# A change to a kernel

A Trainium2 kernel in raw Bass. Each change is traced through the code before it is run; then its result is given, and at the end why.

## The inputs

The reference program's inputs, by name, type and shape:

~~~text
x: float32 [64, 128, 256]
adj: float32 [64, 128, 128]
L0_gnn_Wq: float32 [256, 256]
L0_gnn_bq: float32 [256]
L0_gnn_Wk: float32 [256, 256]
L0_gnn_bk: float32 [256]
L0_gnn_Wv: float32 [256, 256]
L0_gnn_bv: float32 [256]
L0_gnn_Wo: float32 [256, 256]
L0_gnn_bo: float32 [256]
L0_gnn_g1: float32 [256]
L0_gnn_b1: float32 [256]
L0_gnn_g2: float32 [256]
L0_gnn_b2: float32 [256]
L0_gnn_Wf1: float32 [256, 1024]
L0_gnn_bf1: float32 [1024]
L0_gnn_Wf2: float32 [1024, 256]
L0_gnn_bf2: float32 [256]
L1_gnn_W1: float32 [256, 256]
L1_gnn_a_src1: float32 [8, 32]
L1_gnn_a_dst1: float32 [8, 32]
L1_gnn_g1: float32 [256]
L1_gnn_b1: float32 [256]
L1_gnn_W2: float32 [256, 256]
L1_gnn_a_src2: float32 [1, 256]
L1_gnn_a_dst2: float32 [1, 256]
L1_gnn_g2: float32 [256]
L1_gnn_b2: float32 [256]
~~~

## The kernel

This version passes the check below. Parts that the changes do not touch are left out, as marked.

~~~python
from contextlib import ExitStack
import concourse.bass as bass
from concourse import mybir
F32 = mybir.dt.float32
F32R = mybir.dt.float32r
ALU = mybir.AluOpType
ACT = mybir.ActivationFunctionType
AX = mybir.AxisListType.X
P = 128
D = 256
KT = D // P
G = 4
W4 = G * P
H = 8
HD = D // H
HA = HD + 1
FF = 4 * D
FT = FF // P
LOGIT_SCALE = HD ** -0.5
LOG_3_4 = -0.2876820724517809
EXP_LIMIT = 66.0
AVW = 96
ROWS = 40
TROW = 96
def wait_for(eng, sem, value):
    if isinstance(value, int) and value <= 0:
        return
    eng.wait_ge(sem, value)
def build(nc, x, adj, wq, bq, wk, bk, wv, bv, wo, bo, g1, b1, g2, b2, wf1, bf1, wf2, bf2,
          w1, as1, ad1, lg1, lb1, w2, as2, ad2, lg2, lb2, out):
    NG = x.shape[0]
    NC = NG // G
    assert x.shape[1:] == (P, D) and NC >= 4 and NC % 2 == 0
    ctx = ExitStack()
    with ctx:
        def sb(name, shape, dt=F32):
            return ctx.enter_context(nc.sbuf_tensor(name, shape, dt))
        def sem(name):
            return ctx.enter_context(nc.semaphore(name))
# ... lines 40 to 43 left out
        adj_in = [sb(f"adj_in{r}", [P, G, P]) for r in range(2)]
        ident = sb("ident", [P, P])
        neg_half = sb("neg_half", [P, G])
        zero_g = sb("zero_g", [P, G])
# ... lines 48 to 56 stand in the diff
        bcol = sb("bcol", [P, 14])
        sel = sb("sel", [P, H, P], F32R)
        sel_d = sb("sel_d", [P, P])
        sgn = sb("sgn", [ROWS, 1])
# ... lines 61 to 64 left out
        mv = sb("mv", [P, G, 2])
        ve = sb("ve", [P, G])
        rstd = sb("rstd", [P, G])
        neg_mr = sb("neg_mr", [P, G])
# ... lines 69 to 75 stand in the diff
            at = [base]
            def alloc(name, shape, dt=F32):
                t = nc.alloc_sbuf_tensor_at(name, shape, dt, offset=at[0])
                n = 4
                for d in shape[1:]:
                    n *= d
                at[0] += (n + 31) // 32 * 32
                assert at[0] <= limit, name
                return t
# ... lines 85 to 91 stand in the diff
        scaled = {"wf1": o("wf1_g", [P, KT, FF]), "w1": o("w1_g", [P, KT, D]), "w2": o("w2_g", [P, KT, D])}
        prod = o("prod", [P, KT, D])
        wa = o("wa", [P, 2, 2, KT, H])
        wag = o("wag", [P, 2, 2, KT, H])
        wst = o("wst", [P, 2, KT, P])
        wc = o("wc", [P, 2, KT, ROWS])
        grp = o("grp", [ROWS, 16])
        bv_col = o("bv_col", [P, KT])
# ... lines 100 to 115 stand in the diff
        o = overlay(base_of_region, base_of_region + REGION)
        gh = o("gh", [P, FT, W4], F32R)
        gl = o("gl", [P, FT, W4], F32R)
        gf = [o(f"gf{r}", [P, W4]) for r in range(2)]
# ... lines 120 to 128 left out
        pp = [o(f"pp{r}", [P, G, P]) for r in range(2)]
        o_sb = o("o_sb", [P, G, H * HA])
        atc = o("atc", [P, G, D])
        crec = o("crec", [P, G, H])
# ... lines 133 to 146 stand in the diff
        setup_dve = sem("setup_dve")
        setup_pe = sem("setup_pe")
        setup_act = sem("setup_act")
        setup_pool = sem("setup_pool")
        s_clear = sem("s_clear")
        x_in = [sem("x_in0"), sem("x_in1")]
        adj_ld = [sem("adj_ld0"), sem("adj_ld1")]
        ln_st, ln_mv, ln_ve, ln_rs, ln_xn, ln_t, ln_xh, ln_xl = (
            sem(n) for n in ("ln_st", "ln_mv", "ln_ve", "ln_rs", "ln_xn", "ln_t", "ln_xh", "ln_xl"))
        ln_mr = sem("ln_mr")
# ... lines 157 to 167 stand in the diff
        b_h, b_gh, b_gl, b_o, b_x = (sem(n) for n in ("b_h", "b_gh", "b_gl", "b_o", "b_x"))
        c_gt, c_st_done, c_rows, c_rb, c_bqt, c_bq, c_h, c_hb, c_one, c_zero = (
            sem(n) for n in ("c_gt", "c_st_done", "c_rows", "c_rb", "c_bqt", "c_bq", "c_h", "c_hb", "c_one", "c_zero"))
        c_rp, c_lo = sem("c_rp"), sem("c_lo")
        c_bc, c_pp, c_o, c_ev, c_rec, c_att, c_x = (sem(n) for n in ("c_bc", "c_pp", "c_o", "c_ev", "c_rec", "c_att", "c_x"))
        d_bc, d_pp, d_o, d_rec, d_y = (sem(n) for n in ("d_bc", "d_pp", "d_o", "d_rec", "d_y"))
        y_out = [sem("y_out0"), sem("y_out1")]
# ... lines 175 to 180 stand in the diff
            for i in range(2):
                step(i, 0, i)
            with eng.Fori(1, n // 2 - 1) as t:
                step(t * 2, t, 0)
# ... lines 185 to 190 left out
        setup_at = {}
# ... lines 192 to 195 left out
        def _(dve):
            def stats(c, i, g):
                dve.bn_stats(st[:, g, :], xs(i, g)).then_inc(ln_st, 1)
# ... lines 199 to 201 left out
            def normalise(c, i, graphs=range(G)):
                dve.wait_ge(ln_rs, c + 1)
                wait_for(dve, ln_t, c * KT)
                for g in graphs:
                    dve.tensor_scalar(xn[:, g, :], xs(i, g), mv[:, g, 0:1], rstd[:, g:g + 1],
                                      ALU.subtract, ALU.mult).then_inc(ln_xn, 1)
            def ln_lo(c):
                for kt in range(KT):
                    dve.wait_ge(ln_xh, c * KT + kt + 1)
                    dve.tensor_tensor(xl[:, kt, :], F[kt][:], xh[:, kt, :].bitcast(F32), ALU.subtract).then_inc(ln_xl, 1)
            steps = [0]
            def done(ins):
                steps[0] += 1
                ins.then_inc(setup_dve, 1)
            def settle():
                dve.wait_ge(setup_dve, steps[0])
            def split(name, gain_at):
                hi, lo, w = whl[name][0], whl[name][1], stage[name]
                kts = w.shape[1]
                for kt in range(kts):
                    if gain_at is None:
                        done(dve.tensor_copy(hi[:, kt, :], w[:, kt, :]))
                    else:
                        done(dve.tensor_scalar(hi[:, kt, :], w[:, kt, :], cols[:, gain_at + kt:gain_at + kt + 1], None, ALU.mult))
                settle()
                for kt in range(kts):
                    if gain_at is None:
                        done(dve.tensor_tensor(lo[:, kt, :], w[:, kt, :], hi[:, kt, :].bitcast(F32), ALU.subtract))
                    else:
                        done(dve.scalar_tensor_tensor(out=lo[:, kt, :], in0=w[:, kt, :], scalar=cols[:, gain_at + kt:gain_at + kt + 1],
                                                      in1=hi[:, kt, :].bitcast(F32), op0=ALU.mult, op1=ALU.subtract))
# ... lines 233 to 240 left out
            dve.wait_ge(ln_st, G)
            aggr(0)
            setup_at["constants"] = steps[0]
            normalise(0, 0)
            dve.wait_ge(w_in[3], 16 * len(small_cols))
            dve.wait_ge(w_in[0], 64)
# ... lines 247 to 256 stand in the diff
                    done(dve.tensor_copy(b_wide[n][:], b.unsqueeze(2).to_broadcast([P, KT, P])))
                dve.wait_ge(s_ident, 6)
                done(dve.tensor_reduce(grp[:], ident[0:ROWS, :].rearrange("p (a b) -> p a b", b=8), AX, ALU.add))
                done(dve.tensor_tensor(sel[:], ident[:, 0:H].unsqueeze(2).to_broadcast([P, H, P]),
# ... lines 261 to 272 left out
                for layer, (name, heads, gain_at) in enumerate((("w1", H, 24), ("w2", 1, 28))):
# ... lines 274 to 289 left out
                    hi, lo = whl[f"wst{layer + 1}"]
# ... lines 291 to 294 left out
            def setup_biases():
# ... lines 296 to 300 left out
                done(dve.tensor_copy(c1_bc[:], BK[:, 5, 0:D]))
                done(dve.tensor_copy(c2_bc[:], BK[:, 5, D:2 * D]))
                setup_at["all"] = steps[0]
            def a_ft_out(i, par):
# ... lines 305 to 316 stand in the diff
                dve.wait_ge(a_rs, s + 1)
                dve.reciprocal(rinv[:], rsum[:]).then_inc(a_ri, 1)
                dve.wait_ge(a_ri, s + 1)
# ... lines 320 to 391 stand in the diff
                for f in range(FT):
                    if f == 2:
                        dve.wait_ge(ln_st, (i + CB + 2) * G)
                    dve.wait_ge(b_gh, i * FT + f + 1)
                    dve.tensor_tensor(gl[:, f, :], gf[f % 2][:], gh[:, f, :].bitcast(F32), ALU.subtract).then_inc(b_gl, 1)
                    if f == 0:
                        dve.wait_ge(*((b_x, G) if final else (a_x, (i + 2) * G)))
# ... lines 399 to 441 left out
            def next_stats(i, graphs):
                final = isinstance(i, int) and i == NC - 1
# ... lines 444 to 483 left out
            def c1_step(i, half, par):
                back = not (isinstance(i, int) and i == 0)
# ... lines 486 to 522 left out
            def c2_step(i, half, par):
                back = not (isinstance(i, int) and i == 0)
# ... lines 525 to 538 left out
                prev = (i - 1, half - (1 - par), 1 - par)
# ... lines 540 to 560 left out
        def _(sp):
            def gate(sem, value):
                if isinstance(value, int) and value <= 0:
                    return
                sp.wait_ge(sem, value)
                sp.sem_inc(sp_gates, 1)
            def kp(w):
                return w.rearrange("(k p) n -> p k n", p=P)
            for w, name in ((wq, "wq"), (wk, "wk"), (wv, "wv"), (wo, "wo")):
                sp.dma_start(stage[name][:], kp(w)).then_inc(w_in[0], 16)
            def load_adj(i, half, par):
                sp.dma_start(adj_in[par][:], adj[bass.ds(i * G, G)].rearrange("g p n -> p g n")).then_inc(adj_ld[par], 16)
            def load_a(i, half, par):
# ... lines 574 to 577 left out
                load_adj(i, half, par)
                if isinstance(i, int) and i == 0:
                    sp.wait_ge(w_in[3], 16 * len(small_cols))
                    for w, name in ((w1, "w1"), (w2, "w2")):
# ... lines 582 to 599 stand in the diff
                    sp.wait_ge(setup_pool, setup_pool_steps)
                    sp.wait_ge(setup_pe, 2)
# ... lines 602 to 610 stand in the diff
            def c1_step(i, half, par):
                if not (isinstance(i, int) and i == NC - 1):
                    load_c(i + 1, 1 - par, CC)
            def c2_step(i, half, par):
                if not (isinstance(i, int) and i == NC - 1):
                    load_c(i + 1, 1 - par, CD)
                if not (isinstance(i, int) and i == 0):
                    gate(d_y, i * G)
                    sp.dma_start(out[bass.ds(i * G - G, G)].rearrange("g p d -> p g d"), y_sb[1 - par][:]).then_inc(y_out[1 - par], 16)
# ... lines 620 to 624 left out
            sp.dma_start(out[(NC - 1) * G:NC * G].rearrange("g p d -> p g d"), y_sb[1][:]).then_inc(y_out[1], 16)
            sp.wait_ge(y_out[0], Y_START + 16 * (NC // 2))
            sp.wait_ge(y_out[1], Y_START + 16 * (NC // 2))
        @block.gpsimd
        def _(pool):
            pool.sem_inc(c_att, C_START)
            pool.sem_inc(c_x, C_START)
            pool.memset(ident[:], 0.0).then_inc(s_ident, 1)
            pool.memset(neg_half[:], -0.5).then_inc(s_ident, 1)
            pool.memset(eps_l0[:], 1e-5).then_inc(s_ident, 1)
            pool.memset(eps_l1[:], 1e-6).then_inc(s_ident, 1)
            pool.memset(zero_g[:], 0.0).then_inc(s_ident, 1)
            pool.wait_ge(s_ident, 5)
            pool.affine_select(out=ident[:], in_=ident[:], compare_op=ALU.not_equal, fill=1.0, base=0,
# ... lines 639 to 645 stand in the diff
                    pool.tensor_tensor(xs(i, g), xs(i, g), bias[:], ALU.add).then_inc(signal, 1)
            def setup_gains():
                pool.wait_ge(w_in[2], 32)
                pool.wait_ge(w_in[1], 32)
                for name, gain_at in FF_L1:
                    if gain_at is not None:
                        w = stage[name]
                        pool.tensor_tensor(scaled[name][:], w[:],
                                           cols[:, gain_at:gain_at + KT].unsqueeze(2).to_broadcast([P, KT, w.shape[2]]),
                                           ALU.mult).then_inc(setup_pool, 1)
            def setup_lo():
                pool.wait_ge(setup_pool, 3)
                for n, (name, gain_at) in enumerate(FF_L1):
                    hi, lo = whl[name]
                    pool.wait_ge(setup_act, n + 1)
                    pool.tensor_tensor(lo[:], (stage if gain_at is None else scaled)[name][:],
                                       hi[:].bitcast(F32), ALU.subtract).then_inc(setup_pool, 1)
            def rstd_of(c, eps):
                pool.wait_ge(ln_mv, c * G + G)
# ... lines 665 to 676 stand in the diff
            for first, last in ((CA, NC - 1), (CB, NC - 1), (CC, NC - 1), (CD, NC - 1)):
                def norms(i, half, par, first=first):
                    final = isinstance(i, int) and i == NC - 1
                    if first == CC and not (isinstance(i, int) and i < 2):
                        residual(i - 2)
                    if first == CB:
                        add_bias(i, CB, bf2_bc, b_xb)
                    if first == CD:
                        add_bias(i, CD, c2_bc, d_xb)
# ... lines 686 to 696 stand in the diff
                        add_bias(0, CA, bo_bc, a_xb)
                    if first == CC:
                        rows_lo(i, par)
                        add_bias(i, CC, c1_bc, c_xb)
                def rows_lo(e, par):
                    pool.wait_ge(c_rp, e + 1)
                    pool.tensor_tensor(rp[par][32:40, :], rb[32:40, :], rp[par][32:40, :].bitcast(F32), ALU.subtract).then_inc(c_lo, 1)
                    pool.wait_ge(c_lo, e + 1)
                def residual(i):
                    for g in range(G):
                        pool.wait_ge(c_rec, i + 1)
                        wait_for(pool, c_x, i * G + C_START)
                        pool.tensor_tensor(atc[:, g, :].rearrange("p (h d) -> p h d", d=HD),
                                           o_sb[:, g, :].rearrange("p (h c) -> p h c", c=HA)[:, :, 0:HD],
                                           crec[:, g, :].unsqueeze(2).to_broadcast([P, H, HD]), ALU.mult).then_inc(c_att, 1)
# ... lines 712 to 720 left out
        def _(act):
# ... lines 722 to 727 left out
            for dst, r in ((bo_bc, bo), (bf2_bc, bf2)):
                act.dma_start(dst[:], r.partition_broadcast(P)).then_inc(w_in[4], 16)
            def setup_hi():
                act.wait_ge(setup_pool, 3)
                act.wait_ge(w_in[1], 32)
                for name, gain_at in FF_L1:
                    act.activation(whl[name][0][:], (stage if gain_at is None else scaled)[name][:], ACT.Copy).then_inc(setup_act, 1)
            def ln_hi(c):
                for kt in range(KT):
                    act.wait_ge(ln_t, c * KT + kt + 1)
                    act.activation(xh[:, kt, :], F[kt][:], ACT.Copy).then_inc(ln_xh, 1)
            def a_adj(i, par):
                act.wait_ge(adj_t, i + 1)
                act.activation(ft_sb[par][:].rearrange("p g n -> p (g n)"), F[0][:], ACT.Exp,
                               bias=exp_bias[:, 0:1], scale=2.0).then_inc(a_et, 1)
# ... lines 743 to 808 stand in the diff
                    if f == 0:
                        wait_for(act, b_o, i * G)
                    wait_for(act, b_gl, i * FT + (f - 1))
                    act.activation(gf[f % 2][:], BK[:, f % 4, :], ACT.Gelu, bias=bcol[:, 6 + f:7 + f])
                    act.activation(gh[:, f, :], BK[:, f % 4, :], ACT.Gelu, bias=bcol[:, 6 + f:7 + f]).then_inc(b_gh, 1)
                ln_hi(i + CB + 1)
            act.activation(warm[:], zero_g[:], ACT.Gelu)
# ... lines 816 to 834 stand in the diff
                    ln_hi(c)
                if first == CD and not (isinstance(i, int) and i == 0):
                    d_hb(i - 1, 1 - par, 1)
                act.wait_ge(adj_t, c - NC + 1)
                act.activation(gt_sb[par][:].rearrange("p g n -> p (g n)"), F[0][:], ACT.Exp).then_inc(c_gt, 1)
                if first == CC:
                    act.wait_ge(c_rows, i * 5 + 5)
                    wait_for(act, c_lo, i)
                    act.activation(rb[0:ROWS, :], u_sb[:], ACT.Exp).then_inc(c_rb, 1)
                    act.activation(rp[par][0:ROWS, :], u_sb[:], ACT.Exp).then_inc(c_rp, 1)
# ... lines 845 to 881 left out
        def _(pe):
# ... lines 883 to 886 left out
            def wide(dst, name, at):
                hi, lo = whl[name]
# ... lines 889 to 891 left out
            def tall(dst, name, g, start):
                hi, lo = whl[name]
# ... lines 894 to 899 left out
            def ln_turn(c):
                pe.wait_ge(ln_xn, c * G + G)
                for kt in range(KT):
                    for g in range(G):
                        r = pe.transpose(F[kt][:, g * P:(g + 1) * P], xn[:, g, kt * P:(kt + 1) * P], ident[:])
                    r.then_inc(ln_t, 1)
# ... lines 906 to 930 left out
            def a_proj(i, n):
                wait_for(pe, *(((ln_xl, (i + CA) * KT + 2)), (a_ft, i + 1), (a_qkev, i * 4 + 1), (a_qkev, i * 4 + 2))[n])
                wide(F[(n + 1) % 2][:], ("wq", "wk")[n // 2], (n % 2) * P).then_inc(a_qk, 1)
            def a_vproj(i, g):
                n, e = g // 2, g % 2
                pe.wait_ge(a_qkev, i * 4 + 3 + n)
                r = tall(F[1 - n][:, e * D:(e + 1) * D], "wv", g, e == 0)
                if e == 1:
                    r.then_inc(a_v, 1)
            def adj_turn(c, half, par, first):
                before = {CA: 0, CC: NC // 2, CD: NC}[first]
                pe.wait_ge(adj_ld[par], (half + 1 + before) * 16)
                pe.wait_ge(ln_xl, c * KT + 1)
# ... lines 944 to 1038 stand in the diff
                pe.wait_ge(ln_xl, (i + CB) * KT + 2)
                for f in range(FT):
                    wait_for(pe, b_gh, i * FT + (f - 3))
                    wide(BK[:, f % 4, :], "wf1", f * P).then_inc(b_h, 1)
                ln_turn(i + CB + 1)
                hi, lo = whl["wf2"]
                for g in range(G):
                    dst = BK[:, 4 + g % 2, 0:D]
                    n = slice(g * P, (g + 1) * P)
                    wait_for(pe, b_x, i * G + (g - 1))
                    for f in range(FT):
                        pe.wait_ge(b_gl, i * FT + f + 1)
# ... lines 1051 to 1067 left out
            def c_st(i, first, kt):
                pe.wait_ge(ln_xl, (i + first) * KT + 2)
                hi, lo = whl[("wst1", "wst2")[(first - CC) // NC]]
# ... lines 1071 to 1101 left out
            def c_av(i, par, h):
# ... lines 1103 to 1106 left out
                for g in range(G):
                    if h == 0:
                        wait_for(pe, c_ev, i * G + (g - G + 1))
                    for c in range(4):
                        rows = slice(c * HD, (c + 1) * HD)
# ... lines 1112 to 1115 left out
            def c1_step(i, half, par):
                back = not (isinstance(i, int) and i == 0)
# ... lines 1118 to 1151 left out
            def c2_step(i, half, par):
                back = not (isinstance(i, int) and i == 0)
# ... lines 1154 to 1193 left out
~~~

## The check

Each version is built for the chip and then run in the instruction-level simulator with its race detector on. The run must end, and the outputs must be finite and agree with the reference within bounds. A version can fail by a data race, a semaphore race, a deadlock, NaN or inf, wrong values, a read of memory that it has not written, or a refusal by the build. The simulator fills memory that was never written with NaN and refuses most reads of bytes that still belong to an earlier tile.

## Change 1, to the kernel above

~~~diff
--- before.py
+++ after.py
@@ -48,9 +48,10 @@
         eps_l0 = sb("eps_l0", [P, G])
         eps_l1 = sb("eps_l1", [P, G])
         whl = {}
-        for name, kt, n in (("wq", KT, D), ("wk", KT, D), ("wv", KT, D), ("wo", KT, D), ("wf1", KT, FF),
+        for name, kt, n in (("wq", KT, D), ("wk", KT, D), ("wv", KT, D), ("wf1", KT, FF),
                             ("wf2", FT, D), ("w1", KT, D), ("w2", KT, D), ("wst1", KT, P), ("wst2", KT, P)):
             whl[name] = [sb(f"{name}_{part}", [P, kt, n], F32R) for part in ("hi", "lo")]
+        wo_sb = sb("wo_sb", [P, KT, D])
         bo_bc, bf2_bc, c1_bc, c2_bc = (sb(n, [P, D]) for n in ("bo_bc", "bf2_bc", "c1_bc", "c2_bc"))
         warm = sb("warm", [P, G])
         cols = sb("cols", [P, 40])
@@ -69,7 +70,7 @@
         xn = sb("xn", [P, G, D])
         xh = sb("xh", [P, KT, W4], F32R)
         xl = sb("xl", [P, KT, W4], F32R)
-        REGION = 52 * 1024
+        REGION = 58 * 1024
         base_of_region = (nc.sbuf_base + 31) // 32 * 32
         sb("region", [P, REGION // 4 + 8])
         def overlay(base, limit):
@@ -85,7 +86,7 @@
             return alloc
         o = overlay(base_of_x + NG * D * 2, base_of_x + NG * D * 4)
         stage = {"wq": o("s_wq", [P, KT, D]), "wk": o("s_wk", [P, KT, D]), "wv": o("s_wv", [P, KT, D]),
-                 "wo": o("s_wo", [P, KT, D]), "wf1": o("s_wf1", [P, KT, FF]), "wf2": o("s_wf2", [P, FT, D]),
+                 "wo": wo_sb, "wf1": o("s_wf1", [P, KT, FF]), "wf2": o("s_wf2", [P, FT, D]),
                  "w1": o("s_w1", [P, KT, D]), "w2": o("s_w2", [P, KT, D])}
         a_bc = [o(f"a_bc{n}", [P, D]) for n in range(4)]
         o = overlay(base_of_x + 3 * G * D * 4, base_of_x + NG * D * 2)
@@ -100,16 +101,13 @@
         o = overlay(base_of_region, base_of_region + REGION)
         q_sb = [o(f"q{r}", [P, 2, W4]) for r in range(2)]
         k_sb = [o(f"k{r}", [P, 2, W4]) for r in range(2)]
-        kd_sb = [o(f"kd{r}", [P, 2, 4, P]) for r in range(2)]
-        v_sb = [o(f"v{r}", [P, G * H * HA + AVW - HA]) for r in range(2)]
+        v_sb = [o(f"v{r}", [P, G * H * HA]) for r in range(2)]
         ft_sb = [o(f"ft{r}", [P, G, P]) for r in range(2)]
-        e_sb = o("e_sb", [P, H, P])
-        pt_sb = o("pt_sb", [P, H, P])
+        e_sb = o("e_sb", [P, 2 * H, P])
+        pt_sb = [o(f"pt_sb{r}", [P, 2 * H, P]) for r in range(2)]
         att = o("att", [P, D])
-        ah = o("ah", [P, D], F32R)
-        al = o("al", [P, D], F32R)
-        mx = o("mx", [P, H])
-        nmx = o("nmx", [P, H])
+        att_t = o("att_t", [P, D])
+        nmx = o("nmx", [P, 2 * H])
         rsum = o("rsum", [P, H])
         rinv = o("rinv", [P, H])
         b_wide = [o(f"b_wide{n}", [P, KT, P]) for n in range(3)]
@@ -133,14 +131,14 @@
         y_sb = [o(f"y{r}", [P, G, D]) for r in range(2)]
         F = [psum("F0"), psum("F1")]
         BK = ctx.enter_context(nc.psum_tensor("BK", [P, 6, 512], F32))
-        L_ps = BK[:, 0:2, :].rearrange("p a (h n) -> p (a h) n", n=P)
-        ET_ps = BK[:, 2:4, :].rearrange("p a (h n) -> p (a h) n", n=P)
+        LE = BK[:, 0:4, :].rearrange("p r (q n) -> p r q n", n=P)
         O_ps = BK[:, 4, 0:H * HA].rearrange("p (h c) -> p h c", c=HA)
         D_O = (3, 4, 5, 3)
         def head_out(bank, h):
             return BK[:, bank, h * HA:h * HA + AVW]
         def head_in(t, g, h):
             return t[:, (g * H + h) * HA:(g * H + h) * HA + AVW]
+        AT_ps = BK[:, 4, 0:D]
         WO_ps = BK[:, 5, 0:D]
         w_in = [sem("w_in_qkvo"), sem("w_in_ff"), sem("w_in_l1"), sem("w_in_cols"), sem("w_in_rows")]
         s_ident = sem("s_ident")
@@ -157,11 +155,10 @@
         ln_nm = sem("ln_nm")
         adj_t = sem("adj_t")
         sp_gates = sem("sp_gates")
-        kd_ld = [sem("kd_ld0"), sem("kd_ld1")]
         a_et, a_ft, a_qk, a_qkev, a_v, a_vev = (sem(n) for n in ("a_et", "a_ft", "a_qk", "a_qkev", "a_v", "a_vev"))
-        a_l, a_mx, a_nm, a_e, a_tt, a_pt, a_o, a_rs, a_ri, a_att, a_at, a_ah, a_al, a_wo, a_x = (
-            sem(n) for n in ("a_l", "a_mx", "a_nm", "a_e", "a_tt", "a_pt", "a_o", "a_rs", "a_ri", "a_att",
-                             "a_at", "a_ah", "a_al", "a_wo", "a_x"))
+        a_l, a_nm, a_e, a_tt, a_pt, a_o, a_rs, a_ri, a_att, a_at, a_ac, a_wo, a_x = (
+            sem(n) for n in ("a_l", "a_nm", "a_e", "a_tt", "a_pt", "a_o", "a_rs", "a_ri", "a_att", "a_at", "a_ac",
+                             "a_wo", "a_x"))
         a_xb = sem("a_xb")
         b_xb = sem("b_xb")
         c_xb, d_xb = sem("c_xb"), sem("d_xb")
@@ -175,6 +172,8 @@
         C_START, Y_START = 1, 16
         CA, CB, CC, CD = 0, NC, 2 * NC, 3 * NC
         EPS = {CA: eps_l0, CB: eps_l0, CC: eps_l1, CD: eps_l1}
+        def nm_count(c, first):
+            return c if first == CA else c - (CC - NC)
         def xs(i, g):
             return x_all[:, bass.ds((i * G + g) * D, D)]
         def chunks(eng, step, n=NC):
@@ -247,10 +246,11 @@
             split("wq", 8)
             split("wk", 8)
             split("wv", 8)
-            split("wo", None)
             dve.wait_ge(setup_pe, 1)
             done(dve.tensor_tensor(bcol[:, 0:4], BK[:, 4, 0:4], cols[:, 2:6], ALU.add))
             done(dve.tensor_tensor(bv_col[:], BK[:, 4, 4:6], cols[:, 6:8], ALU.add))
+            settle()
+            done(dve.tensor_scalar(bcol[:, 0:2], bcol[:, 0:2], LOGIT_SCALE, None, ALU.mult))
             setup_at["projections"] = steps[0]
             def setup_rows():
                 for n, b in enumerate((bv_col[:], cols[:, 22:24], cols[:, 26:28])):
@@ -305,12 +305,16 @@
                 dve.wait_ge(a_et, i + 1)
                 f = ft_sb[par][:].rearrange("p g n -> p (g n)")
                 dve.scalar_tensor_tensor(out=f, in0=F[0][:], scalar=1.0 / 3.0, in1=f, op0=ALU.add, op1=ALU.mult).then_inc(a_ft, 1)
-            def a_max(s):
-                dve.wait_ge(a_l, s + 1)
-                dve.tensor_reduce(mx[:], L_ps, AX, ALU.max).then_inc(a_mx, 1)
-                dve.wait_ge(a_mx, s + 1)
-                wait_for(dve, a_e, s)
-                dve.tensor_scalar(nmx[:], mx[:], -LOGIT_SCALE, None, ALU.mult).then_inc(a_nm, 1)
+            def a_max(sp, half):
+                if half == 0:
+                    dve.wait_ge(a_l, sp + 1)
+                dve.tensor_reduce(nmx[:, half * H:(half + 1) * H].rearrange("p (r q) -> p r q", r=2), LE[:, 2 * half:2 * half + 2],
+                                  AX, ALU.max, negate=True).then_inc(a_nm, 1)
+            def a_pt_out(sp, par, pp, r):
+                dve.wait_ge(a_tt, sp * 4 + (r + 1))
+                f = ft_sb[par][:, 2 * pp:2 * pp + 2, :].unsqueeze(2).to_broadcast([P, 2, KT, P])
+                dve.tensor_tensor(pt_sb[pp][:, 4 * r:4 * r + 4, :].rearrange("p (g t) n -> p g t n", t=KT),
+                                  LE[:, r].rearrange("p (g t) n -> p g t n", t=KT), f, ALU.mult).then_inc(a_pt, 1)
             def a_norm(s):
                 dve.wait_ge(a_o, s + 1)
                 dve.tensor_scalar(rsum[:], O_ps[:, :, HD], 1e-6, None, ALU.max).then_inc(a_rs, 1)
@@ -320,72 +324,67 @@
                 wait_for(dve, a_at, s)
                 dve.tensor_tensor(att[:].rearrange("p (h d) -> p h d", d=HD), O_ps[:, :, 0:HD],
                                   rinv[:].unsqueeze(2).to_broadcast([P, H, HD]), ALU.mult).then_inc(a_att, 1)
-            def a_al_out(s):
-                dve.wait_ge(a_ah, s + 1)
-                dve.tensor_tensor(al[:], WO_ps, ah[:].bitcast(F32), ALU.subtract).then_inc(a_al, 1)
-            def a_pt_out(s, par, g):
-                dve.wait_ge(a_tt, s + 1)
-                wait_for(dve, a_o, s)
-                dve.tensor_tensor(pt_sb[:], ET_ps, ft_sb[par][:, g, :].unsqueeze(1).to_broadcast([P, H, P]), ALU.mult).then_inc(a_pt, 1)
             def a_resid(i, g, s):
                 dve.wait_ge(a_wo, s + 1)
                 dve.wait_ge(a_xb, i * G + g + 1)
                 dve.tensor_tensor(xs(i, g), WO_ps, xs(i, g), ALU.add).then_inc(a_x, 1)
-            def a_ln(i, g, half, par):
+            def a_stats(i, half, par, graphs):
                 final = isinstance(i, int) and i == NC - 1
-                nxt = 0 if final else i + 1
-                if g == 1:
+                if graphs[0] == 0:
                     if final:
                         dve.wait_ge(a_x, G)
                     elif par == 0:
                         dve.wait_ge(x_in[1], (half + 1) * 16)
                     else:
                         dve.wait_ge(x_in[0], (half + 2) * 16)
-                    for n in range(G):
-                        stats(i + CA + 1, nxt, n)
-                    dve.wait_ge(ln_st, (i + CA + 2) * G)
-                if g == 2:
-                    normalise(i + CA + 1, nxt, (0, 1))
-                if g == 3:
-                    normalise(i + CA + 1, nxt, (2, 3))
+                for n in graphs:
+                    stats(i + CA + 1, 0 if final else i + 1, n)
             def a_step(i, half, par):
-                first = isinstance(i, int) and i == 0
-                for g in range(G):
-                    s = i * G + (g - G)
-                    prev = not (first or (isinstance(s, int) and s == 0))
-                    if g == 0:
+                first, tail = (isinstance(i, int) and i == n for n in (0, NC))
+                for pp in range(2):
+                    s, sp = i * G + (2 * pp - G), i * 2 + (pp - 2)
+                    back = not (isinstance(s, int) and s < 2)
+                    old = not (isinstance(s, int) and s < 3)
+                    if not first:
+                        a_max(sp, 0)
+                    if pp == 0:
                         ln_lo(i + CA)
                     if not first:
-                        a_max(s)
-                    if not (first or isinstance(s, int) and s < 2):
-                        a_resid(*((i - 2, g + 2) if g < 2 else (i - 1, g - 2)), s - 2)
-                    if prev:
-                        a_norm(s - 1)
-                        a_al_out(s - 1)
-                    if g == 0:
+                        a_max(sp, 1)
+                        a_pt_out(sp, 1 - par, pp, 0)
+                    if back:
+                        a_norm(s - 2)
+                    if pp == 0 and not tail:
                         a_ft_out(i, par)
                         if first:
                             setup_rows()
-                    a_ln(i, g, half, par)
                     if not first:
-                        a_pt_out(s, 1 - par, g)
-                    if g == 1:
+                        a_pt_out(sp, 1 - par, pp, 1)
+                    if old:
+                        a_resid(*((i - 2, 1) if pp == 0 else (i - 2, 3)), s - 3)
+                    if pp == 0 and not tail:
+                        a_stats(i, half, par, (0, 1))
+                    if back:
+                        a_norm(s - 1)
+                    if not first:
+                        a_pt_out(sp, 1 - par, pp, 2)
+                        a_pt_out(sp, 1 - par, pp, 3)
+                    if pp == 0 and not tail:
+                        a_stats(i, half, par, (2, 3))
+                        dve.wait_ge(ln_st, (i + CA + 2) * G)
+                    if back:
+                        a_resid(*((i - 2, 2) if pp == 0 else (i - 1, 0)), s - 2)
+                    if pp == 0 and not tail:
                         aggr(i + CA + 1)
                 if first:
                     setup_biases()
             chunks(dve, a_step)
-            ln_lo(CB)
-            for g in range(G):
-                s = (NC - 1) * G + g
-                a_max(s)
-                a_resid((s - 2) // G, (s - 2) % G, s - 2)
-                a_norm(s - 1)
-                a_al_out(s - 1)
-                a_pt_out(s, (NC - 1) % 2, g)
-            a_resid(NC - 1, G - 2, NG - 2)
+            a_step(NC, NC // 2, 0)
+            a_norm(NG - 2)
+            a_resid(NC - 1, 1, NG - 3)
             a_norm(NG - 1)
-            a_al_out(NG - 1)
-            a_resid(NC - 1, G - 1, NG - 1)
+            a_resid(NC - 1, 2, NG - 2)
+            a_resid(NC - 1, 3, NG - 1)
             def b_step(i, half, par):
                 final = isinstance(i, int) and i == NC - 1
                 nxt = 0 if final else i + 1
@@ -582,18 +581,9 @@
                         sp.dma_start(stage[name][:], kp(w)).then_inc(w_in[2], 16)
                     for w, name in ((wf1, "wf1"), (wf2, "wf2")):
                         sp.dma_start(stage[name][:], kp(w)).then_inc(w_in[1], 16)
-            def spread_k(i, par):
-                gate(a_qkev, i * 4 + 4)
-                for g in range(G):
-                    gate(a_l, i * G + (g - 1))
-                    for r in range(4):
-                        rows = slice(HD * r, HD * r + HD)
-                        sp.dma_start(kd_sb[g % 2][rows, :, r, :], k_sb[par][rows, :, g * P:(g + 1) * P]).then_inc(kd_ld[g % 2], 16)
             def a_step(i, half, par):
                 if not (isinstance(i, int) and i == NC - 1):
                     load_a(i + 1, half + par, 1 - par)
-                if not (isinstance(i, int) and i == 0):
-                    spread_k(i - 1, 1 - par)
                 if isinstance(i, int) and i == 1:
                     sp.wait_ge(setup_dve, setup_at["all"])
                     sp.wait_ge(setup_act, setup_act_steps)
@@ -602,9 +592,8 @@
             for r in range(2):
                 sp.sem_inc(y_out[r], Y_START)
             load_a(0, 0, 0)
-            sp.wait_ge(s_clear, 4)
+            sp.wait_ge(s_clear, 2)
             chunks(sp, a_step)
-            spread_k(NC - 1, (NC - 1) % 2)
             def load_c(i, par, first):
                 gate(adj_t, i + (first - CB - 1))
                 sp.dma_start(adj_in[par][:], adj[bass.ds(i * G, G)].rearrange("g p n -> p g n")).then_inc(adj_ld[par], 16)
@@ -639,7 +628,6 @@
                                pattern=[[-1, P]], channel_multiplier=1).then_inc(s_ident, 1)
             for r in range(2):
                 pool.memset(v_sb[r][:], 1.0).then_inc(s_clear, 1)
-                pool.memset(kd_sb[r][:], 0.0).then_inc(s_clear, 1)
             def add_bias(i, first, bias, signal):
                 for g in range(G):
                     pool.wait_ge(ln_xn, (i + first) * G + G)
@@ -665,12 +653,12 @@
                 pool.tensor_tensor(ve[:], mv[:, :, 1], eps[:], ALU.add).then_inc(ln_ve, 1)
                 pool.wait_ge(ln_ve, c + 1)
                 pool.tensor_tensor(rstd[:], ve[:], neg_half[:], ALU.pow).then_inc(ln_rs, 1)
-            def neg_mean_of(c):
+            def neg_mean_of(c, first):
                 pool.wait_ge(ln_rs, c + 1)
                 pool.tensor_tensor(ve[:], mv[:, :, 0], rstd[:], ALU.mult).then_inc(ln_mr, 1)
-                pool.wait_ge(ln_mr, c - CC)
+                pool.wait_ge(ln_mr, nm_count(c, first))
                 pool.tensor_tensor(neg_mr[:], zero_g[:], ve[:], ALU.subtract).then_inc(ln_nm, 1)
-                pool.wait_ge(ln_nm, c - CC)
+                pool.wait_ge(ln_nm, nm_count(c, first))
             rstd_of(0, EPS[CA])
             pool.wait_ge(w_in[3], 16 * len(small_cols))
             setup_gains()
@@ -686,11 +674,11 @@
                     if first == CA and not (isinstance(i, int) and i == 0):
                         add_bias(i, CA, bo_bc, a_xb)
                     if not (final and first == CD):
-                        if first >= CC:
+                        if first != CB:
                             pool.wait_ge(ln_xn, (i + first + 1) * G)
                         rstd_of(i + first + 1, EPS[first + NC] if final else EPS[first])
-                        if first >= CC:
-                            neg_mean_of(i + first + 1)
+                        if first != CB:
+                            neg_mean_of(i + first + 1, first)
                     if first == CA and isinstance(i, int) and i == 0:
                         setup_lo()
                         pool.wait_ge(setup_dve, setup_at["all"])
@@ -743,66 +731,87 @@
             def a_qk_out(i, par, n):
                 dst = (q_sb, k_sb)[n // 2][par][:, n % 2, :]
                 act.wait_ge(a_qk, i * 4 + n + 1)
-                act.activation(dst, F[(n + 1) % 2][:], ACT.Identity, bias=bcol[:, n:n + 1]).then_inc(a_qkev, 1)
+                act.activation(dst, F[(n + 1) % 2][:], ACT.Identity, bias=bcol[:, n:n + 1],
+                               scale=LOGIT_SCALE if n < 2 else 1.0).then_inc(a_qkev, 1)
             def a_v_out(i, par, n):
                 act.wait_ge(a_v, i * 2 + n + 1)
                 for e in range(2):
                     r = act.activation(v_sb[par][:, (2 * n + e) * H * HA:(2 * n + e + 1) * H * HA].rearrange("p (h c) -> p h c", c=HA)[:, :, 0:HD],
                                        F[1 - n][:, e * D:(e + 1) * D].rearrange("p (h c) -> p h c", c=HD), ACT.Copy)
                 r.then_inc(a_vev, 1)
-            def a_front(i, par, g):
-                if g == 0:
-                    a_qk_out(i, par, 0)
-                if g == 1:
-                    a_qk_out(i, par, 2)
-                if g == 3:
-                    a_v_out(i, par, 0)
-                    a_v_out(i, par, 1)
-            def a_front_early(i, par, g):
-                if g == 0:
-                    ln_hi(i + CA)
-                    a_adj(i, par)
-                    if isinstance(i, int) and i == 0:
-                        act.wait_ge(setup_dve, setup_at["projections"])
-                if g == 1:
-                    a_qk_out(i, par, 1)
-                if g == 2:
-                    a_qk_out(i, par, 3)
-            def a_exps(s):
-                act.wait_ge(a_nm, s + 1)
-                wait_for(act, a_tt, s)
-                for h in range(H):
-                    r = act.activation(e_sb[:, h, :], L_ps[:, h, :], ACT.Exp, bias=nmx[:, h:h + 1], scale=LOGIT_SCALE)
-                r.then_inc(a_e, 1)
-            def a_ah_out(s):
+            def a_exps(sp, r):
+                if r % 2 == 0:
+                    act.wait_ge(a_nm, sp * 2 + (r // 2 + 1))
+                for q in range(4):
+                    j = 4 * r + q
+                    e = act.activation(e_sb[:, j, :], LE[:, r, q, :], ACT.Exp, bias=nmx[:, j:j + 1], scale=1.0)
+                e.then_inc(a_e, 1)
+            def a_att_copy(s):
                 act.wait_ge(a_at, s + 1)
-                act.activation(ah[:], WO_ps, ACT.Copy).then_inc(a_ah, 1)
+                wait_for(act, a_wo, s)
+                act.activation(att_t[:], AT_ps, ACT.Copy).then_inc(a_ac, 1)
+            def normalise(i, first, graphs):
+                if isinstance(i, int) and i == NC - 1:
+                    if first == CD:
+                        return
+                    nxt = 0
+                else:
+                    nxt = i + 1
+                c = i + first + 1
+                act.wait_ge(ln_nm, nm_count(c, first))
+                act.wait_ge(ln_t, c * KT)
+                for g in graphs:
+                    act.activation(xn[:, g, :], xs(nxt, g), ACT.Identity, scale=rstd[:, g:g + 1],
+                                   bias=neg_mr[:, g:g + 1]).then_inc(ln_xn, 1)
             def a_step(i, half, par):
-                for g in range(G):
-                    s = i * G + (g - G)
-                    first = isinstance(i, int) and i == 0
-                    if g == 0:
-                        a_front_early(i, par, g)
+                first, tail = (isinstance(i, int) and i == n for n in (0, NC))
+                for pp in range(2):
+                    s, sp = i * G + (2 * pp - G), i * 2 + (pp - 2)
+                    back = not (isinstance(s, int) and s < 2)
+                    if pp == 0:
+                        ln_hi(i + CA)
                     if not first:
-                        a_exps(s)
-                    if g > 0:
-                        a_front_early(i, par, g)
-                    if not (first or (isinstance(s, int) and s == 0)):
-                        a_ah_out(s - 1)
-                    a_front(i, par, g)
-                if isinstance(i, int) and i == 0:
+                        a_exps(sp, 0)
+                    if pp == 0 and not tail:
+                        a_adj(i, par)
+                        if first:
+                            act.wait_ge(setup_dve, setup_at["projections"])
+                    if not first:
+                        a_exps(sp, 1)
+                    if pp == 1 and not tail:
+                        a_qk_out(i, par, 3)
+                    if back:
+                        a_att_copy(s - 2)
+                    if pp == 0 and not tail:
+                        a_qk_out(i, par, 0)
+                    if pp == 1 and not tail:
+                        normalise(i, CA, (0, 1))
+                    if not first:
+                        a_exps(sp, 2)
+                        a_exps(sp, 3)
+                    if not tail:
+                        if pp == 0:
+                            a_qk_out(i, par, 1)
+                        else:
+                            a_v_out(i, par, 0)
+                    if back:
+                        a_att_copy(s - 1)
+                    if not tail:
+                        if pp == 0:
+                            a_qk_out(i, par, 2)
+                        else:
+                            normalise(i, CA, (2, 3))
+                            a_v_out(i, par, 1)
+                if first:
                     setup_hi()
             act.wait_ge(s_ident, 6)
             act.activation(warm[:], zero_g[:], ACT.Exp)
             act.wait_ge(setup_dve, setup_at["constants"])
-            act.wait_ge(s_clear, 4)
+            act.wait_ge(s_clear, 2)
             chunks(act, a_step)
-            ln_hi(CB)
-            for g in range(G):
-                s = (NC - 1) * G + g
-                a_exps(s)
-                a_ah_out(s - 1)
-            a_ah_out(NG - 1)
+            a_step(NC, NC // 2, 0)
+            a_att_copy(NG - 2)
+            a_att_copy(NG - 1)
             def b_step(i, half, par):
                 for f in range(FT):
                     act.wait_ge(b_h, i * FT + f + 1)
@@ -816,19 +825,6 @@
             act.wait_ge(a_x, NG)
             chunks(act, b_step)
             act.activation(warm[:], zero_g[:], ACT.Exp)
-            def normalise(i, first, graphs):
-                if isinstance(i, int) and i == NC - 1:
-                    if first == CD:
-                        return
-                    nxt = 0
-                else:
-                    nxt = i + 1
-                c = i + first + 1
-                act.wait_ge(ln_nm, c - CC)
-                act.wait_ge(ln_t, c * KT)
-                for g in graphs:
-                    act.activation(xn[:, g, :], xs(nxt, g), ACT.Identity, scale=rstd[:, g:g + 1],
-                                   bias=neg_mr[:, g:g + 1]).then_inc(ln_xn, 1)
             def c_front(i, par, first):
                 c = i + first
                 if not (isinstance(c, int) and c == CC):
@@ -944,95 +940,107 @@
                 for g in range(G):
                     r = pe.transpose(F[0][:, g * P:(g + 1) * P], adj_in[par][:, g, :], ident[:])
                 r.then_inc(adj_t, 1)
-            def a_front_a(i, g):
-                for n in ((0,), (1,), (3,), ())[g]:
-                    a_proj(i, n)
-                if g == 3:
-                    a_vproj(i, 1)
-                    a_vproj(i, 2)
-            def a_front_b(i, g):
-                if g == 1:
-                    a_proj(i, 2)
-                if g == 2:
-                    a_vproj(i, 0)
-                if g == 3:
-                    a_vproj(i, 3)
-            def a_logits(s, i, par, g):
+            def a_logits(sp, i, par, pp):
                 pe.wait_ge(a_qkev, i * 4 + 4)
-                wait_for(pe, a_e, s)
-                pe.wait_ge(kd_ld[g % 2], (i * 2 + (g // 2 + 1)) * 64)
-                for t in range(2):
-                    r = pe.matmul(BK[:, t, :], q_sb[par][:, t, g * P:(g + 1) * P], kd_sb[g % 2][:, t].rearrange("p h n -> p (h n)"),
-                                  start=True, stop=True)
-                r.then_inc(a_l, 1)
-            def a_turn(s):
-                pe.wait_ge(a_e, s + 1)
-                wait_for(pe, a_pt, s)
+                wait_for(pe, a_pt, sp * 4)
+                for g in range(2):
+                    n = slice((2 * pp + g) * P, (2 * pp + g + 1) * P)
+                    for t in range(KT):
+                        for r in range(4):
+                            rows = slice(r * HD, (r + 1) * HD)
+                            m = pe.matmul(LE[:, r, 2 * g + t, :], q_sb[par][rows, t, n], k_sb[par][rows, t, n],
+                                          start=True, stop=True, tile_position=(r * HD, 0))
+                m.then_inc(a_l, 1)
+            def a_turn(sp, r):
+                pe.wait_ge(a_e, sp * 4 + (r + 1))
+                for q in range(4):
+                    m = pe.transpose(LE[:, r, q, :], e_sb[:, 4 * r + q, :], ident[:])
+                m.then_inc(a_tt, 1)
+            def a_av(s, sp, i, par, pp, g):
+                pe.wait_ge(a_vev, i * 2 + 2)
+                pe.wait_ge(a_pt, sp * 4 + 4)
+                wait_for(pe, a_ac, s)
                 for h in range(H):
-                    r = pe.transpose(ET_ps[:, h, :], e_sb[:, h, :], ident[:])
-                r.then_inc(a_tt, 1)
-            def a_av(s, i, par, g):
-                pe.wait_ge(a_vev, i * 2 + 2)
-                pe.wait_ge(a_pt, s + 1)
-                wait_for(pe, a_att, s)
-                for h in range(H):
-                    r = pe.matmul(head_out(4, h), pt_sb[:, h, :], head_in(v_sb[par], g, h), start=True, stop=True)
-                r.then_inc(a_o, 1)
+                    j, at = 4 * (h % 4) + 2 * g + h // 4, ((2 * pp + g) * H + h) * HA
+                    for c in range(4):
+                        rows = slice(c * HD, (c + 1) * HD)
+                        m = pe.matmul(O_ps[rows, h, :], pt_sb[pp][:, j, rows], v_sb[par][:, at:at + HA],
+                                      start=True, stop=True, tile_position=(0, c * HD))
+                m.then_inc(a_o, 1)
             def a_attn_turn(s):
                 pe.wait_ge(a_att, s + 1)
+                for kt in range(KT):
+                    m = pe.transpose(AT_ps[:, kt * P:(kt + 1) * P], att[:, kt * P:(kt + 1) * P], ident[:])
+                m.then_inc(a_at, 1)
+            def a_out(s):
+                pe.wait_ge(a_ac, s + 1)
                 wait_for(pe, a_x, s)
                 for kt in range(KT):
-                    r = pe.transpose(BK[:, 5, kt * P:(kt + 1) * P], att[:, kt * P:(kt + 1) * P], ident[:])
-                r.then_inc(a_at, 1)
-            def a_out(s):
-                pe.wait_ge(a_al, s + 1)
-                hi, lo = whl["wo"]
-                for kt in range(KT):
-                    n = slice(kt * P, (kt + 1) * P)
-                    pe.matmul(WO_ps, ah[:, n], hi[:, kt, :], start=(kt == 0), stop=False)
-                    pe.matmul(WO_ps, al[:, n], hi[:, kt, :], start=False, stop=False)
-                    r = pe.matmul(WO_ps, ah[:, n], lo[:, kt, :], start=False, stop=(kt == KT - 1))
-                r.then_inc(a_wo, 1)
+                    m = pe.matmul(WO_ps, att_t[:, kt * P:(kt + 1) * P], wo_sb[:, kt, :], start=(kt == 0), stop=(kt == KT - 1))
+                m.then_inc(a_wo, 1)
             def a_step(i, half, par):
-                first = isinstance(i, int) and i == 0
-                for g in range(G):
-                    s = i * G + (g - G)
-                    prev = not (first or (isinstance(s, int) and s == 0))
-                    if g == 0:
+                first, tail = (isinstance(i, int) and i == n for n in (0, NC))
+                for pp in range(2):
+                    s, sp = i * G + (2 * pp - G), i * 2 + (pp - 2)
+                    back = not (isinstance(s, int) and s < 2)
+                    old = not (isinstance(s, int) and s < 3)
+                    before = (i - 2, par, 1) if pp == 0 else (i - 1, 1 - par, 0)
+                    if isinstance(i, int) and i == 1 and pp == 0:
+                        pe.wait_ge(setup_dve, setup_at["all"])
+                    if not first:
+                        a_logits(sp, i - 1, 1 - par, pp)
+                    if pp == 0:
                         wait_for(pe, a_vev, i * 2)
                         ln_turn(i + CA)
+                    if back:
+                        a_av(s - 2, sp - 1, *before, 0)
+                    if old:
+                        a_out(s - 3)
+                    if not tail:
+                        if pp == 0:
+                            adj_turn(i + CA, half, par, CA)
+                            if first:
+                                pe.wait_ge(setup_dve, setup_at["projections"])
+                        else:
+                            a_proj(i, 3)
                     if not first:
-                        a_logits(s, i - 1, 1 - par, g)
-                    if not (first or isinstance(s, int) and s < 2):
+                        a_turn(sp, 0)
+                    if pp == 0 and not tail:
+                        a_proj(i, 0)
+                    if back:
+                        a_attn_turn(s - 2)
+                    if pp == 1 and not tail:
+                        a_vproj(i, 0)
+                    if not first:
+                        a_turn(sp, 1)
+                    if back:
+                        a_av(s - 1, sp - 1, *before, 1)
                         a_out(s - 2)
-                    if g == 0:
-                        adj_turn(i + CA, half, par, CA)
-                    if g == 0 and first:
-                        pe.wait_ge(setup_dve, setup_at["projections"])
-                    if prev:
-                        a_av(s - 1, *((i - 2, par, G - 1) if g == 0 else (i - 1, 1 - par, g - 1)))
-                    a_front_a(i, g)
-                    if prev:
+                    if not tail:
+                        if pp == 0:
+                            a_proj(i, 1)
+                        else:
+                            a_vproj(i, 1)
+                            a_vproj(i, 2)
+                    if not first:
+                        a_turn(sp, 2)
+                        a_turn(sp, 3)
+                    if back:
                         a_attn_turn(s - 1)
-                    a_front_b(i, g)
-                    if isinstance(i, int) and i == 1 and g == 0:
-                        pe.wait_ge(setup_dve, setup_at["all"])
-                    if not first:
-                        a_turn(s)
+                    if not tail:
+                        if pp == 0:
+                            a_proj(i, 2)
+                        else:
+                            a_vproj(i, 3)
                 if first:
                     setup_biases()
             chunks(pe, a_step)
-            pe.wait_ge(a_vev, 2 * NC)
-            ln_turn(CB)
-            for g in range(G):
-                s = (NC - 1) * G + g
-                a_logits(s, NC - 1, (NC - 1) % 2, g)
-                a_out(s - 2)
-                a_av(s - 1, (s - 1) // G, (s - 1) // G % 2, (s - 1) % G)
-                a_attn_turn(s - 1)
-                a_turn(s)
+            a_step(NC, NC // 2, 0)
+            a_av(NG - 2, NG // 2 - 1, NC - 1, 1, 1, 0)
+            a_out(NG - 3)
+            a_attn_turn(NG - 2)
+            a_av(NG - 1, NG // 2 - 1, NC - 1, 1, 1, 1)
             a_out(NG - 2)
-            a_av(NG - 1, NC - 1, (NC - 1) % 2, G - 1)
             a_attn_turn(NG - 1)
             a_out(NG - 1)
             def b_step(i, half, par):
~~~

### Trace

1. Hunks in order.
- `whl` loses `wo`; plain `wo_sb` replaces it and its stage slot. `REGION` becomes 58 KiB.
- Region overlay: `kd_sb`, `ah`, `al`, `mx` go; `e_sb` has 16 blocks, `pt_sb` becomes two buffers, `att_t` is new, `v_sb` shrinks.
- PSUM: `LE` is banks 0-3, `O_ps` and `AT_ps` share bank 4, `WO_ps` is bank 5.
- Semaphores: `kd_ld`, `a_mx`, `a_ah`, `a_al` go; `a_ac` is new. `nm_count` is new.
- DVE, ACT and PE `a_step` work on pairs of graphs, with a tail call `a_step(NC, NC // 2, 0)`. Phase-A normalisation moves to ACT, and `neg_mean_of` runs for CA.
- SP drops `spread_k`; `s_clear` is awaited at 2.

2. Space in the overlay. q and k take 16384, v 8448, ft 4096, e 8192, pt 16384, att and att_t 2048, nmx/rsum/rinv 128, b_wide 3072. The total is 58752 against 59392, so the assert holds.

3. Space in SBUF. The old stage overlay filled 32768 bytes, which fits `NG * D * 2` for NG = 64. Adding printed buffers: adj_in 4096, ident 512, small tiles 160, whl 57344, wo_sb 2048, bias rows 4096, cols/bcol 224, sel and sel_d 4608, sgn/mv/ve/rstd/neg_mr 160, xn/xh/xl 12288, region 59424: 144960. With x at 65536 this is 210496, against about 212,800 (the Trainium skill's SBUF page gives about 208 KiB usable). The about 2,300 bytes left must hold lines 61 to 64, which are left out; `st`, whose declaration is not printed, needs about 100. No printed line overflows.

4. Head indexing. Head h = 4t + r lies at partitions 32r of slice t. `a_logits` writes `LE[:, r, 2 * g + t, :]`; `a_exps` stores j = 4r + q; `a_av` reads `j = 4 * (h % 4) + 2 * g + h // 4`. For h = 5, g = 1: r = 1, t = 1, q = 3, j = 7 both ways. The mask `[P, 2, KT, P]` follows (g t). `nmx` is written at half*8 + 4r' + q, the same j.

5. Scale. Q is evicted with `scale=LOGIT_SCALE`, and ACT adds bias after scale, so bias must be scaled: `bcol[:, 0:2]` is multiplied in place after `settle()`, before "projections", for which ACT waits. `negate=True` gives minus the maximum of already scaled logits, matching `scale=1.0`.

6. Do row tiles collide in a PSUM bank? The PSUM page warns that different row tiles must not write one bank × quadrant at once. Row tile r writes only bank r. In `a_av` the four column tiles write different partitions of bank 4, which is allowed; every matmul has start=True and nothing accumulates. The single increment on the last logits matmul is sound because the TensorE page says matmuls complete in program order.

7. LE lifetimes for pair sp. Logits wait `a_pt >= sp*4`, hence all earlier products are finished. ACT bank r waits `a_nm` sp*2+1 or +2; DVE may then read banks 2-3 while ACT reads 0-1. `a_turn(sp, r)` waits `a_e` sp*4+r+1, and DVE reads bank r after `a_tt`. No bank has two engines on it.
`a_max` has lost its `a_e` wait: could it overwrite `nmx` early? `a_l` of sp follows `a_pt` of sp-1, which follows `a_tt` and `a_e`. The same chain protects `e_sb`.

8. Bank 4 sharing. `a_av(s)` waits `a_ac >= s`, so the copy of s-1 has left `AT_ps`. `a_norm` reads `O_ps` before `a_att`; `a_attn_turn` waits `a_att >= s+1` before overwriting. `att_t` is rewritten only after `a_wo >= s`. Bank 5 is guarded by `a_x >= s`.

9. Double buffers. `pt_sb[pp]` for sp was read by `a_av` of sp-2, issued during sp-1; DVE writes after `a_tt` of sp, a later PE instruction. `v_sb[par]` at step i was last read for block i-2 in pp 0, and its `v_out` follows the pp 1 projections. `ft_sb[par]` is rewritten after `a_exps(sp, 0)`, whose chain includes every product of step i-1.

10. Normalisation. For i = 0, c = 1: ACT waits `ln_nm` 1 and `ln_t` 2; pool produces both counts once per step, reaching NC at c = CB. CC then starts at c = 2NC+1, where `nm_count` gives NC+1: continuous. Does `aggr(c+1)` overwrite `mv` while pool reads it for neg_mean? DVE's `ln_lo` at that step needs `ln_xh`, `ln_t`, `ln_xn`, then ACT's `ln_nm` wait, so the read is over. `rstd` and `neg_mr` are rewritten only after `pool.wait_ge(ln_xn, (i + first + 1) * G)`. DVE increments `ln_xn` for c = 0 and ACT for c = 1, ordered through `ln_t`.

11. Deadlock, middle trip pp 0. PE runs logits, ln_turn, av(s-2), out(s-3), adj_turn and turn 0; DVE needs turn 0 before `a_norm(s-2)`, which attn_turn(s-2) needs next. ACT copies s-2 after exps 1, which precedes turn 1. out(s-2) needs resid(s-3), which DVE does after turn 1's product. av(s-1) feeds `a_norm(s-1)`, then turns 2 and 3, fed by exps 2 and 3. In pp 1, `normalise` waits for `aggr`, issued at the end of DVE's pp 0. v_out 0 needs vproj 1, issued before turn 2. No cycle appears.

12. Step 0. ACT's normalise waits for pool, which waits for `aggr(1)` after `setup_rows`; part of that function is left out. PE's `setup_biases` needs projections and their evictions, not normalise. PE at i = 1 waits setup "all" before logits, and DVE reaches it without step 1.

13. Tail. At i = NC, pp 1 has s = NG-2: residuals reach NG-4, copies NG-3. Afterwards av(NG-2) needs `a_ac` NG-2, present; out(NG-3) needs `a_x` NG-3, present; the last three follow in turn. Residual indices (NC-1, 1..3) match. Before phase B overwrites the region, ACT waits `a_x >= NG`.

14. `wo_sb` is loaded under `w_in[0]`, awaited at 64 by DVE before "projections", for which PE waits. `k_sb` replaces `kd_sb`, so the removed DMA waits guarded nothing left.

15. Weighing. The riskiest access is `AT_ps` over `O_ps` in bank 4, closed by `wait_for(pe, a_ac, s)` and the `a_att` wait. Remaining doubts are space in unseen lines and the row-tiled fp32 matmul's acceptance. The version is expected to pass.

Verdict before the run: it passes the check (chance of passing: 80 in 100).

### Result

The version passed the check. It also gave the right result on a Trainium2 chip.

## Why change 1 passed

A near version failed with a data race:

~~~text
PsumBankConflict: PSUM bank conflict (core 0): DVE READ(BK) and the earlier PE WRITE(BK) both use PSUM bank 5, partitions 0-31, and nothing orders them: the earlier instruction is PE instruction #106 and engine DVE is only synchronized with PE instructions through #98.
Prior Instruction I-5537 :  PE Matmult out=[dt.float32@BK_set+1664:[[3072, 128], [1, 128]]] in=[dt.float32@k0_72_set+98816:[[1024, 32], [1, 128]], dt.float32@q0_70_set+98816:[[1024, 32], [1, 128]]] start_tensor_calc=True stop_tensor_calc=True tile_size=(32, 128) tile_position=(96, 0) 
[cut]
~~~

From that version to this one:

~~~diff
--- before.py
+++ after.py
@@ -986,4 +986,6 @@
                     old = not (isinstance(s, int) and s < 3)
                     before = (i - 2, par, 1) if pp == 0 else (i - 1, 1 - par, 0)
+                    if isinstance(i, int) and i == 1 and pp == 0:
+                        pe.wait_ge(setup_dve, setup_at["all"])
                     if not first:
                         a_logits(sp, i - 1, 1 - par, pp)
@@ -1031,6 +1033,4 @@
                         else:
                             a_vproj(i, 3)
-                    if isinstance(i, int) and i == 1 and pp == 0:
-                        pe.wait_ge(setup_dve, setup_at["all"])
                 if first:
                     setup_biases()
~~~

The easiest place to break was the hand-over of PSUM from setup to the first pair. Before the change, `a_logits` wrote `BK[:, 0:2]`. Attention's first write to banks 2 and 3 was `a_turn`, and `pe.wait_ge(setup_dve, setup_at["all"])` stood just ahead of it. The new `LE = BK[:, 0:4, :]` makes `a_logits` itself write all four banks, so the wait must now precede the logits, and it does. `setup_at["all"]` counts every setup step of DVE, each signalled by its own instruction.

The near version held that wait after the logits and the turns of the same pass. Its message names a PE matmul at element 1664 with row pitch 3072 and `tile_position=(96, 0)`. 1664 = 3 × 512 + 128, so this is `LE[:, 3, 1, :]`: r = 3, g = 0, t = 1. Its "bank 5" is therefore likely a chip bank, with `F[0]` and `F[1]` ahead of `BK`, and not `BK[:, 5]`. The DVE read is likely in a setup line left out. DVE was synchronised with PE only through #98 and the write is #106.

The message requires an order here; the Trainium skill's PSUM page makes two engines on one bank and quadrant at once a hardware error. The near version on a chip: not run.

The trace in hindsight. One clause of step 10 is wrong: of the two counts it names, pool produces only `ln_nm`, while `ln_t` is incremented by PE in `ln_turn`; the order it concludes still holds. Step 12 holds the deciding fact, "PE at i = 1 waits setup "all" before logits", but uses it for deadlock only and does not tie it to DVE's setup reads of `BK`. Step 7 checks bank sharing within and between pairs only, not against setup, and step 15 names `AT_ps` over `O_ps` as the riskiest access, so the hazard shown by the near run was closed without being stated. Step 3's "NG = 64" is inferred, and its space total leaves out lines 61 to 64. Step 12 also speaks of PE's `setup_biases`, whose body is left out. The result settles the doubts of step 15: the space sufficed and the build accepted the row-tiled fp32 matmul. It also settles that this run had no deadlock.

To carry over. When a change lets an earlier instruction write more PSUM banks, find which setup reads still use those banks and check that the one-time setup wait stands before that first write.
